# A change to a kernel

A Trainium2 kernel in raw Bass. Each change is traced through the code before it is run; then its result is given, and at the end why.

## The inputs

From the reference program:

~~~python
kernel_name = 'mk_xattn_ffn_d2_seqx_r4_0787e5'
~~~

The reference program's inputs, by name, type and shape:

~~~text
x: float32 [2, 1024, 256]
ctx_1024: float32 [2, 77, 256]
L0_xattn_Wq: float32 [256, 16, 64]
L0_xattn_Wk: float32 [256, 16, 64]
L0_xattn_Wv: float32 [256, 16, 64]
L0_xattn_scale_q: float32 [64]
L0_xattn_scale_k: float32 [64]
L0_xattn_Wo: float32 [16, 64, 256]
L0_xattn_bo: float32 [256]
L0_ffn_router_w: float32 [256, 8]
L0_ffn_w_in: float32 [8, 256, 256]
L0_ffn_b_in: float32 [8, 256]
L0_ffn_w_out: float32 [8, 256, 256]
L0_ffn_b_out: float32 [8, 256]
L1_xattn_W: float32 [256, 512]
L1_xattn_b: float32 [256]
L1_ffn_router_w: float32 [8, 256]
L1_ffn_router_b: float32 [8]
L1_ffn_w1: float32 [8, 1024, 256]
L1_ffn_b1: float32 [8, 1024]
L1_ffn_w2: float32 [8, 256, 1024]
L1_ffn_b2: float32 [8, 256]
~~~

## The kernel

This version passes the check below. Parts that the changes do not touch are left out, as marked.

~~~python
import math
from contextlib import ExitStack
import concourse.bass as bass
from concourse import mybir
F32, F16, I32, U32 = mybir.dt.float32, mybir.dt.float16, mybir.dt.int32, mybir.dt.uint32
ALU = mybir.AluOpType
ACT = mybir.ActivationFunctionType
AX = mybir.AxisListType
P = 128
RSQRT_SEED = 0x5F3759DF
def product(shape):
    r = 1
# ... lines 13 to 25 left out
class LayerNorm:
    def __init__(self, n, sem, region, at, ps, D, tiles):
# ... lines 28 to 30 left out
        self.xT, at = carve(region, at, [2, 2 * D // P, P], F16)
# ... lines 32 to 35 left out
        self.before = n // 2 * tiles
# ... lines 37 to 45 left out
def build(nc, x, ctx_t, wq, wk, wv, scale_q, scale_k, wo, bo, rw0, w_in0, b_in0, w_out0, b_out0,
          cw1_t, cw2_t, cb, rw1_t, rb1, w1_t, b1, w2_t, b2, out):
    T, D = x.shape
    DC = D // P
    NT = T // P
    NB = 2
    L = ctx_t.shape[1] // NB
    DH = scale_q.shape[0]
    HE = wq.shape[1]
    NH = HE // DH
    NP = NH // 2
# ... lines 57 to 59 left out
    E = rw0.shape[1]
# ... lines 61 to 65 left out
    WS = 64.0
# ... lines 67 to 69 left out
    NEG = -3.0e38
# ... lines 71 to 74 left out
    with ExitStack() as ctx:
# ... lines 76 to 78 left out
        def sem(name):
            if name not in sems:
                sems[name] = ctx.enter_context(nc.semaphore(name))
            return sems[name]
# ... lines 83 to 85 left out
        X = sb("x_res", [P, NT, D], F32)
# ... lines 87 to 92 left out
        PSUM = ctx.enter_context(nc.psum_tensor("banks", [P, 8, 512], F32))
        bank = [PSUM[:, i, :] for i in range(8)]
# ... lines 95 to 136 left out
        ident_h = sb("ident_h", [P, P], F16)
        before = sb("before", [P, P], F16)
# ... lines 139 to 142 left out
        first8 = sb("first8", [P, E], F32)
# ... lines 144 to 147 left out
        rws = sb("rws", [P, 2, 2, DC, E], F16)
        rbb = sb("rbb", [P, E], F32)
# ... lines 150 to 158 left out
        heads = sb("heads", [P, max(4 * NH, 2 * max(NSLOTS))], F32)
        mxs = heads[:, 0:NH]
        rq = heads[:, NH:3 * NH].rearrange("p (b h) -> p b h", b=2)
        lg = sb("lg", [P, NT, E], F32)
# ... lines 163 to 168 stand in the diff
        rows_dram = [nc.dram_tensor("normed_rows", [T, 2 * D], F16).ap(),
                     nc.dram_tensor("gated_rows", [T, ROW1 // 2], U32).ap()]
        y_dram = nc.dram_tensor("sorted_y", [NQS[0] * P, D], F32).ap()
        chunks = []
        for dc in range(DC):
            chunks.append((wq[dc * P:(dc + 1) * P, :], wq_h[:, dc, :], wq_l[:, dc, :]))
        chunks.append((cw1_t.rearrange("(c p) n -> p c n", p=P), wc[:, 0, :, :], wc[:, 1, :, :]))
        chunks.append((None, rws[:, 0, :, :, :].rearrange("p a b c -> p (a b c)"),
                       rws[:, 1, :, :, :].rearrange("p a b c -> p (a b c)")))
# ... lines 178 to 187 left out
        for store, src in ((w1s, w1_t), (w2s, w2_t)):
            v = store.rearrange("p (e s n) -> p e s n", s=2, n=per)
            for e in range(E):
                for part in range(per // CH):
                    c = slice(part * CH, (part + 1) * CH)
# ... lines 193 to 225 left out
        for layer, (H, wa, wb, b_s) in enumerate(((H0, wb_in, wb_out, b_in0_s), (H1, w1s, w2s, b1_s))):
# ... lines 227 to 232 left out
            m.xT, at = carve(SLR, 0, [m.XB, 2 * DC, m.SW], F16)
# ... lines 234 to 259 left out
        token_gates = gates[:, :, :].rearrange("p c t -> p (c t)").rearrange("p (t c) -> p t c", c=2)
        behind = route1[:, 1040:1040 + NQS[1]]
        routes = [route0, route1]
        def hot_of(layer):
            return routes[layer][:, 640:640 + NT * E // 2].bitcast(F16).rearrange("p (t e) -> p t e", e=E)
        onehots = [onehot0, onehot1]
        GP = 4
        groups = [(a, min(a + GP, KC)) for a in range(0, KC, GP)]
# ... lines 268 to 275 stand in the diff
        trios = [range(j, min(j + 3, NP)) for j in range(0, NP, 3)]
        def trio_ps(home, j):
            return home[j // 3][:, j % 3 * PW:(j % 3 + 1) * PW]
        k_home, v_home = (bank[3], bank[4], bank[5]), (bank[1], bank[2], bank[6])
        def vw_pair(n):
            return bank[6 + n // 2 % 2].rearrange("p (a d) -> p a d", d=D)
        def vw_at(s):
            return range(VW_STEP * (s - 1), VW_STEP * (s + (s == VW_STEPS - 1))) if 1 <= s < VW_STEPS else ()
        c_ps = [bank[6][:, 0:D], bank[7][:, 0:D]]
        RANKS = bank[7][:, 128:128 + (NT + 1) * E].rearrange("p (t e) -> p t e", e=E)
        FULL = NP // 3
        LAST = slice(FULL * 6, NH)
        def slot_columns(m, j):
            return bank[7 * (j % 2)].bitcast(F16)[:, 0:2 * DC * m.SW].rearrange("p (c t) -> p c t", t=m.SW)
# ... lines 290 to 319 left out
        def _(sp):
# ... lines 321 to 347 left out
            def turn_norm(o, i):
                sp.wait_ge(o.lo, i + 1)
                if i >= 2:
                    sp.wait_ge(sem("logits_done" if o.n else "q_done"), i - 1)
                sp.dma_start(o.xT[:, i % 2], o.rows[:, i % 2, :], transpose=True).then_inc(norm_turned(o, i)[0], 16)
# ... lines 353 to 423 left out
            for t in (slice(0, NT // 2), slice(NT // 2, NT)):
                sp.dma_start(ov[:, t, :], X[:, t, :]).then_inc(sem("residual_out"), 16)
            sp.wait_ge(sem("gates_ready"), 2)
            sp.dma_start(rows_v[1][:, :, D:D + 2].bitcast(F32).rearrange("t p k -> p t k"), token_gates).then_inc(sem("gates_kept"), 16)
# ... lines 428 to 437 left out
        def _(pool):
            g = nc.gpsimd
            chain = [0]
            def link(ins):
                chain[0] += 1
                ins.then_inc(sem("pool_chain"), 1)
                pool.wait_ge(sem("pool_chain"), chain[0])
# ... lines 445 to 454 left out
            link(g.affine_select(out=spread, in_=spread, compare_op=ALU.is_ge, fill=0.0, base=0,
                                 pattern=[[1, NP * P]], channel_multiplier=-DH))
            g.affine_select(out=spread, in_=spread, compare_op=ALU.is_ge, fill=0.0, base=DH - 1,
                            pattern=[[-1, NP * P]], channel_multiplier=DH).then_inc(sem("spread_ready"), 1)
            def x_rstd(g4):
                pool.wait_ge(sem("x_variances"), g4 + 1)
                n = slice(g4 * NT // 4, (g4 + 1) * NT // 4)
                link(g.tensor_tensor(x_rv[:, n, 0], x_mv[:, n, 1], neghalf[:, 0:1].to_broadcast([P, NT // 4]), ALU.pow))
# ... lines 463 to 465 left out
            for t in (ident_h[:, :], ident_f):
                link(g.memset(t, 0.0))
                link(g.affine_select(out=t, in_=t, compare_op=ALU.not_equal, fill=1.0, base=0,
                                     pattern=[[-1, P]], channel_multiplier=1))
# ... lines 470 to 477 left out
            link(g.memset(rounding[:, :, :], 0.0))
            g.memset(rounding[0:1, NT, :], ALMOST_HALF)
            g.iota(iota_s[:, :, :], pattern=[[P, max(NQS)], [0, 2]], base=0, channel_multiplier=0,
# ... lines 481 to 487 stand in the diff
            link(g.iota(tokens[:, :, 1], pattern=[[P, NT]], base=1, channel_multiplier=1,
                        allow_small_or_imprecise_dtypes=True))
            g.iota(iota_r[:, :, :], pattern=[[1, P], [0, 2]], base=0, channel_multiplier=0,
                   allow_small_or_imprecise_dtypes=True).then_inc(sem("consts_ready"), 1)
            def split_lo(k):
                pool.wait_ge(sem("chunk_scaled"), scaled(k))
                g.tensor_tensor(chunks[k][2], staged(k), chunks[k][1], ALU.subtract).then_inc(sem(f"chunk_lo{k % 2}"), 1)
# ... lines 495 to 501 left out
            def norm_lo(o, i):
                pool.wait_ge(o.hi, i + 1)
                r = o.rows[:, i % 2, :]
                g.tensor_tensor(r[:, D:2 * D], o.full32[:, i % 2, :], r[:, 0:D], ALU.subtract).then_inc(o.lo, 1)
            def q_rms(i):
                pool.wait_ge(sem("q_ms"), i + 1)
                v = rq[:, i % 2, :]
                link(g.tensor_tensor(v, v, neghalf[:, 0:1].to_broadcast([P, NH]), ALU.pow))
            def p_rows(i):
                return pb[i % 3][:, 0:NS].rearrange("p (h k) -> p h k", k=L)
            def scale_scores(i):
                pool.wait_ge(sem("scores_shifted"), i + 1)
                g.tensor_tensor(p_rows(i), p_rows(i), rq[:, i % 2, :, None].to_broadcast([P, NH, L]),
                                ALU.mult).then_inc(sem("scores_scaled"), 1)
            def norm_weights(i):
                pool.wait_ge(sem("row_sums"), i + 1)
                g.tensor_tensor(p_rows(i), p_rows(i), rs[:, i % 2, :, None].to_broadcast([P, NH, L]),
# ... lines 519 to 535 left out
            def gather_rows(layer, j):
                m = moes[layer]
                for a in range(m.A):
# ... lines 539 to 547 left out
                    g.indirect_dma_start(
                        out=m.rows[:, j % m.RING, a, :].bitcast((F16, U32)[layer]), out_offset=None,
                        in_=rows_dram[layer],
                        in_offset=bass.IndirectOffsetOnAxis(ap=index[:, q:q + 1], axis=0)).then_inc(
# ... lines 552 to 571 left out
            def gather_y(layer, i, ring):
                n = ring.shape[1]
                for c in range(2):
                    if i >= n:
                        pool.wait_ge(sem(f"y_used{layer}"), 2 * (i - n) + c + 1)
                    g.indirect_dma_start(
                        out=ring[:, i % n, c, :], out_offset=None, in_=y_dram,
                        in_offset=bass.IndirectOffsetOnAxis(ap=slots[:, i, c:c + 1], axis=0)).then_inc(
                        sem(f"y_gathered{layer}_{i % n}"), 16)
            def scatter_y(j):
# ... lines 582 to 587 left out
                g.indirect_dma_start(
                    out=out, out_offset=bass.IndirectOffsetOnAxis(ap=back[:, j:j + 1], axis=0),
                    in_=m.y[:, j % m.YB, 0, :], in_offset=None, compute_op=ALU.add).then_inc(sem("y_scattered"), 16)
# ... lines 591 to 600 left out
        def _(act):
            s_ = nc.scalar
            def split_hi(k):
# ... lines 604 to 606 left out
                s_.activation(chunks[k][1], staged(k), ACT.Copy, scale=WS).then_inc(sem(f"chunk_hi{k % 2}"), 1)
                if by_pool(k):
                    act.wait_ge(sem(f"chunk_hi{k % 2}"), k // 2 + 1)
                    s_.activation(staged(k), staged(k), ACT.Copy, scale=WS).then_inc(sem("chunk_scaled"), 1)
# ... lines 611 to 614 left out
            def norm(o, i):
# ... lines 616 to 622 left out
                s_.activation(o.full32[:, i % 2, :], X[:, i, :], ACT.Identity, bias=r[:, 1:2], scale=r[:, 0:1]).then_inc(
                    o.full, 1)
            def norm_hi(o, i):
# ... lines 626 to 633 left out
                s_.activation(o.rows[:, i % 2, 0:D], o.full32[:, i % 2, :], ACT.Copy).then_inc(o.hi, 1)
# ... lines 635 to 655 left out
            def vw_hi(n):
                act.wait_ge(sem("vw_done"), n + 2)
                b, c = divmod(n, KC)
                s_.activation(vw[:, b, c:c + 2, 0, :], vw_pair(n), ACT.Copy, scale=WS).then_inc(sem("vw_hi"), 1)
            def aggregated(n):
                return min(n + 1, NT) + max(0, n - 2)
            def root(n):
                act.wait_ge(sem("variances"), aggregated(n))
                at = 2 * (n % 2)
                s_.activation(rows2_var[:, at:at + 2], rows2_mv[:, n % 2, :, 1], ACT.Sqrt, bias=ln_eps[:, 0:1],
                              scale=1.0).then_inc(sem("roots"), 1)
            def norm_later(o, i, n):
# ... lines 668 to 671 left out
                s_.activation(o.full32[:, i % 2, :], X[:, i, :], ACT.Identity, bias=rows2_off[:, k:k + 1],
                              scale=rows2_rstd[:, k:k + 1]).then_inc(o.full, 1)
            def columns(o, i, user, earlier=0):
# ... lines 675 to 677 left out
                s_.activation(o.xT[:, i % 2], o.ps, ACT.Copy).then_inc(o.cols, 1)
            def q_hi(i):
# ... lines 680 to 682 left out
                s_.activation(qh, q_ps, ACT.Copy).then_inc(sem("q_hi"), 1)
                if i >= 1:
                    act.wait_ge(sem("ssq_done"), i)
                s_.activation(qsq, q_ps, ACT.Square, scale=1.0 / WS).then_inc(sem("q_sq"), 1)
            def exp(i):
                act.wait_ge(sem("scores_scaled"), i + 1)
                v = pb[i % 3][:, 0:NS]
                s_.activation(v, v, ACT.Exp, scale=1.0 / (WS * WS)).then_inc(sem("exp_done"), 1)
            def pt_hi(i, n):
# ... lines 692 to 695 left out
                s_.activation(pt[:, i % 2, 0, a:b, :], bank[6 + (NG * i + n) % 2][:, 0:(b - a) * P].rearrange(
                    "p (c t) -> p c t", t=P), ACT.Copy, scale=PS).then_inc(sem("pt_hi"), 1)
            for s in range(NT + 9):
# ... lines 699 to 707 left out
                if BY_PE <= s - 7 < NT:
                    columns(ln1, s - 7, "logits_done")
# ... lines 710 to 724 left out
                    pt_hi(s - 4, 0)
                    pt_hi(s - 4, 1)
                if s == 0:
                    k_hi()
# ... lines 729 to 739 stand in the diff
                if j >= 2:
                    act.wait_ge(*up_done(0, j - 1))
                s_.activation(m.xT[:, j % 2], slot_columns(m, j), ACT.Copy).then_inc(sem("slot_cols"), 1)
            def gelu(layer, j):
                v = moes[layer].g[:, j % 2]
                act.wait_ge(sem("h_biased"), made(layer, j + 1))
                s_.activation(v, v, ACT.Gelu_apprx_tanh).then_inc(sem("gelu"), 1)
            def hidden_hi(layer, j):
# ... lines 748 to 752 left out
                s_.activation(m.hh[:, j % 2], v, ACT.Copy).then_inc(sem("h_hi"), 1)
# ... lines 754 to 768 left out
            s_.activation(root_ready[:, :], ln_eps[:, :], ACT.Sqrt)
            for s in range(NT + 7):
                if 0 <= s - 2 < NT + 3:
                    root(s - 2)
                if 0 <= s - 7 < NT:
                    columns(ln3, s - 7, "logits_done", NT)
# ... lines 775 to 785 left out
            def gate(j):
# ... lines 787 to 789 left out
                s_.activation(v, v, ACT.Copy, scale=slot_gates[:, j:j + 1]).then_inc(sem("y_gated"), 1)
# ... lines 791 to 803 left out
        def _(dve):
            v = nc.vector
            chain = [0]
            def link(ins):
                chain[0] += 1
                ins.then_inc(sem("dve_chain"), 1)
                dve.wait_ge(sem("dve_chain"), chain[0])
            v.memset(kbh, 0.0).then_inc(sem("kb_zeroed"), 1)
            v.memset(kbl, 0.0).then_inc(sem("kb_zeroed"), 1)
            def mark(ins):
                chain[0] += 1
                ins.then_inc(sem("dve_chain"), 1)
                return chain[0]
            def x_stats(tiles):
# ... lines 818 to 822 left out
                dve.wait_ge(sem("dve_chain"), made_st)
                for i in tiles:
                    made_mv = mark(v.bn_aggr(x_mv[:, i, :], x_st6[:, i, :]))
                    if i % quarter == quarter - 1:
                        dve.wait_ge(sem("dve_chain"), made_mv)
                        var = x_mv[:, i + 1 - quarter:i + 1, 1]
                        v.tensor_scalar_add(var, var, LN_EPS).then_inc(sem("x_variances"), 1)
            def norm_lo(o, i):
                dve.wait_ge(o.hi, i + 1)
                r = o.rows[:, i % 2, :]
                v.tensor_tensor(r[:, D:2 * D], o.full32[:, i % 2, :], r[:, 0:D], ALU.subtract).then_inc(o.lo, 1)
# ... lines 834 to 849 left out
            for n in range(3):
                link(v.tensor_tensor(t, y, y, ALU.mult))
                link(v.scalar_tensor_tensor(out=t, in0=t, scalar=-0.5, in1=kp, op0=ALU.mult, op1=ALU.mult))
                ins = v.scalar_tensor_tensor(out=y, in0=t, scalar=1.5, in1=y, op0=ALU.add, op1=ALU.mult)
# ... lines 854 to 857 left out
            def k_norm():
# ... lines 859 to 862 left out
                cut = 2 * 3 * NB * L
# ... lines 864 to 874 left out
            def mean_bias():
                dve.wait_ge(sem("cb_loaded"), 32)
                dve.wait_ge(sem("mean_done"), 1)
                v.tensor_tensor(cb_s, vw_pair(0), cb_s, ALU.add).then_inc(sem("ctx_bias_ready"), 1)
# ... lines 879 to 882 left out
            def vw_lo(n):
# ... lines 884 to 886 left out
                v.scalar_tensor_tensor(out=w[:, :, 1, :], in0=vw_pair(n), scalar=WS, in1=w[:, :, 0, :], op0=ALU.mult,
                                       op1=ALU.subtract).then_inc(sem("vw_ready"), 1)
            def k_lo():
                for h in range(2):
                    dve.wait_ge(sem("kb_hi"), h + 1)
                    rows = slice(h * DH, (h + 1) * DH)
                    v.tensor_tensor(kbl[rows, :, :, h, :], kf[rows].rearrange("p j (b k) -> p j b k", b=NB),
                                    kbh[rows, :, :, h, :], ALU.subtract).then_inc(sem("kb_ready"), 1)
            def split_lo(k):
# ... lines 896 to 898 left out
                v.scalar_tensor_tensor(out=chunks[k][2], in0=staged(k), scalar=WS, in1=chunks[k][1],
                                       op0=ALU.mult, op1=ALU.subtract).then_inc(sem(f"chunk_lo{k % 2}"), 1)
            def q_ms(i):
                dve.wait_ge(sem("ssq_done"), i + 1)
                if i >= 6:
                    dve.wait_ge(sem("logits_done"), i - 5)
                if i >= 2:
                    dve.wait_ge(sem("scores_scaled"), i - 1)
                v.tensor_scalar(rq[:, i % 2, :], SSQ, 1.0 / DH, RMS_EPS, ALU.mult, ALU.add).then_inc(sem("q_ms"), 1)
            def shift(i):
# ... lines 909 to 911 left out
                v.tensor_reduce(mxs[:, 0:FULL * 6].rearrange("p (b h) -> p b h", b=FULL), full, axis=AX.X, op=ALU.max)
                link(v.tensor_reduce(mxs[:, LAST], last, axis=AX.X, op=ALU.max))
# ... lines 914 to 918 left out
                v.tensor_tensor(row[:, 0:FULL * 6, :].rearrange("p (b h) k -> p b h k", b=FULL), full,
                                mxs[:, 0:FULL * 6].rearrange("p (b h) -> p b h", b=FULL)[:, :, :, None].to_broadcast(
                                    [P, FULL, 6, L]), ALU.subtract)
                v.tensor_tensor(row[:, LAST, :], last, mxs[:, LAST][:, :, None].to_broadcast([P, NH - FULL * 6, L]),
                                ALU.subtract).then_inc(sem("scores_shifted"), 1)
            def sums(i):
# ... lines 925 to 927 left out
                link(v.tensor_reduce(rs[:, i % 2, :], pb[i % 3][:, 0:NS].rearrange("p (h k) -> p h k", k=L), axis=AX.X,
                                     op=ALU.add))
                v.reciprocal(rs[:, i % 2, :], rs[:, i % 2, :]).then_inc(sem("row_sums"), 1)
            def pt_lo(i, n):
                a, b = groups[n]
                dve.wait_ge(sem("pt_hi"), NG * i + n + 1)
                v.scalar_tensor_tensor(out=pt[:, i % 2, 1, a:b, :], in0=bank[6 + (NG * i + n) % 2][
                    :, 0:(b - a) * P].rearrange("p (c t) -> p c t", t=P), scalar=PS, in1=pt[:, i % 2, 0, a:b, :],
                    op0=ALU.mult, op1=ALU.subtract).then_inc(sem("pt_lo"), 1)
            def q_lo(i):
                dve.wait_ge(sem("q_sq"), i + 1)
                v.tensor_tensor(ql, q_ps, qh, ALU.subtract).then_inc(sem("q_lo"), 1)
            def add_attn(i):
                dve.wait_ge(sem("attn_done"), i + 1)
                dve.wait_ge(ln0.full, i + 1)
# ... lines 943 to 959 stand in the diff
                for n in vw_at(s - 1)[::2]:
                    vw_lo(n)
                if s == VW_STEPS:
                    mean_bias()
# ... lines 964 to 971 left out
                    pt_lo(s - 5, 1)
                if 0 <= s - 4 < LEAD + 1:
                    sums(s - 4)
                if 0 <= s - 5 < NT:
# ... lines 976 to 983 stand in the diff
                    split_lo(0)
                    split_lo(1)
                if 2 <= s < NT:
                    norm_lo(ln0, s)
                if s == 0:
                    norm_lo(ln0, 1)
                if LEAD < s - 3 < NT:
                    sums(s - 3)
# ... lines 992 to 999 left out
                if s == 2:
                    mean()
                if s == 3:
# ... lines 1003 to 1008 stand in the diff
                def cut(n):
# ... lines 1010 to 1062 stand in the diff
                where = where.rearrange("p c t -> p t c")
                rr, qq = (r[:, k:k + NT].bitcast(F16).rearrange("p (t c) -> p t c", c=2) for k in (1280, 1296))
                link(v.tensor_scalar(qq, where, TO_SLOTS, -TO_SLOTS, ALU.add, ALU.add))
                link(v.scalar_tensor_tensor(out=rr, in0=where, scalar=ALMOST_HALF, in1=qq, op0=ALU.add, op1=ALU.subtract))
                def twice(n, count):
                    return iota_r[:, None, 0:n, :].to_broadcast([P, count, n, 2])
                def per_token(w, n):
                    return w[:, :, None, :].to_broadcast([P, w.shape[1], n, 2])
                at_q = r[:, 128:128 + NT * NQ].bitcast(F16).rearrange("p (t q c) -> p t q c", q=NQ, c=2)
                link(v.tensor_tensor(at_q, iota_s[:, None, 0:NQ, :].to_broadcast([P, NT, NQ, 2]), per_token(qq, NQ),
                                     ALU.is_equal))
                v.tensor_tensor(at_q, at_q, per_token(tokens[:, :, :], NQ), ALU.mult).then_inc(sem("places"), 1)
                for half in range(2):
                    n = slice(half * NT // 2, (half + 1) * NT // 2)
                    v.tensor_tensor(onehots[layer][:, n, :, :], twice(P, NT // 2), per_token(rr[:, n, :], P),
                                    ALU.is_equal).then_inc(sem("rows_hot"), 1)
                dve.wait_ge(sem("tokens_done"), layer + 1)
                found, later = bank[6][:, 0:NQ], bank[6][:, NQ:2 * NQ]
                v.tensor_scalar(index[:, 0:NQ], found, -1.0, 0.0, ALU.add, ALU.max).then_inc(sem("routed"), 1)
                if layer == 0:
                    link(v.tensor_scalar(slots[:, :, :], where, ALMOST_HALF, None, ALU.add))
                ge_e = r[:, 1376:1376 + NSLOT * (E - 1)].rearrange("p (s e) -> p s e", e=E - 1)
                link(v.tensor_tensor(ge_e, iota_s[:, 0:NSLOT, 0:1].to_broadcast([P, NSLOT, E - 1]),
                                     ends[:, None, 1:E].to_broadcast([P, NSLOT, E - 1]), ALU.is_ge))
                es = r[:, 1376 + NSLOT * (E - 1):1376 + NSLOT * E]
                link(v.tensor_reduce(es, ge_e, axis=AX.X, op=ALU.add))
                link(v.tensor_copy(expert[:, 0, 0:NSLOT], es))
# ... lines 1090 to 1095 stand in the diff
                    v.tensor_scalar(second, later, 0.0, None, ALU.is_gt)
                    link(v.scalar_tensor_tensor(out=empty, in0=found, scalar=0.0, in1=behind, op0=ALU.is_equal,
                                                op1=ALU.mult))
                    v.tensor_tensor(back, found, empty, ALU.add).then_inc(sem("back_ready"), 1)
            def slot_gate(j):
# ... lines 1101 to 1103 left out
                v.scalar_tensor_tensor(out=slot_gates[:, j:j + 1], in0=pair[:, 1:2], scalar=second[:, j:j + 1],
                                       in1=pair[:, 0:1], op0=ALU.mult, op1=ALU.add).then_inc(sem("slot_gated"), 1)
            def expert_at(j):
                expert_of[j] = dve.value_load(expert[0:1, 0, j:j + 1], min_val=0, max_val=E - 1)
            def slot_weights(j, a):
# ... lines 1109 to 1111 left out
                half = slice(a * m.H // 2, (a + 1) * m.H // 2)
                src = m.wa[:, bass.ds(expert_of[j] * (2 * DC * m.H), 2 * DC * m.H)].rearrange("p (s n) -> p s n", n=m.H)
                v.tensor_copy(w_slot[:, :, half], src[:, :, half]).then_inc(sem("slot_weights"), 1)
            def slot_bias(layer, j):
# ... lines 1116 to 1120 left out
                v.scalar_tensor_tensor(out=m.g[:, j % 2], in0=hidden(m, j), scalar=1.0 / WS,
                                       in1=bias[:, :, None].to_broadcast([P, m.HC, m.SW]),
                                       op0=ALU.mult, op1=ALU.add).then_inc(sem("h_biased"), 1)
            def slot_lo(layer, j):
                m = moes[layer]
                dve.wait_ge(sem("h_hi"), made(layer, j + 1))
                v.tensor_tensor(m.hl[:, j % 2], m.g[:, j % 2], m.hh[:, j % 2], ALU.subtract).then_inc(sem("h_lo"), 1)
            def slot_out(layer, j):
# ... lines 1129 to 1136 left out
                v.scalar_tensor_tensor(out=m.y[:, j % m.YB], in0=slot_banks(m, j), scalar=1.0 / WS,
                                       in1=b2[:, None, :].to_broadcast([P, m.A, D]),
                                       op0=ALU.mult, op1=ALU.add).then_inc(sem("y_ready"), 1)
# ... lines 1140 to 1197 left out
            def add_linear(i):
                dve.wait_ge(ln2.full, i + 1)
                dve.wait_ge(sem("linear_done"), i + 1)
                v.scalar_tensor_tensor(out=X[:, i, :], in0=c_ps[i % 2], scalar=1.0 / WS, in1=X[:, i, :],
                                       op0=ALU.mult, op1=ALU.add).then_inc(sem("linear_added"), 1)
            route(0)
# ... lines 1204 to 1209 stand in the diff
                    dve.wait_ge(sem(f"y_gathered0_{a % NG_BUF}"), 32 * (a // NG_BUF + 1))
                    v.scalar_tensor_tensor(out=X[:, a, :], in0=yg[:, a % NG_BUF, 0, :], scalar=gates[:, 0, a:a + 1],
                                           in1=X[:, a, :], op0=ALU.mult, op1=ALU.add).then_inc(sem("y_used0"), 1)
                if 0 <= b < NT:
                    add_linear(b)
                if 0 <= a < NT:
                    dve.wait_ge(sem("y_used0"), 2 * a + 1)
                    v.scalar_tensor_tensor(out=X[:, a, :], in0=yg[:, a % NG_BUF, 1, :], scalar=gates[:, 1, a:a + 1],
                                           in1=X[:, a, :], op0=ALU.mult, op1=ALU.add).then_inc(sem("y_used0"), 1)
                if 0 <= b < NT:
                    dve.wait_ge(sem("linear_added"), b + 1)
                    stat_b = mark(v.bn_stats(st6[:, ln3.n, :], X[:, b, :]))
                if 0 <= a < NT:
                    dve.wait_ge(sem("y_used0"), 2 * a + 2)
                    stat_a = mark(v.bn_stats(st6[:, ln2.n, :], X[:, a, :]))
                n = s - 2
                if 0 <= n < NT + 3:
# ... lines 1227 to 1231 left out
                    if 0 <= b < NT:
                        dve.wait_ge(sem("dve_chain"), stat_b)
                        v.bn_aggr(own[:, 1, :], st6[:, ln3.n, :]).then_inc(sem("variances"), 1)
                    if 0 <= a < NT:
                        dve.wait_ge(sem("dve_chain"), stat_a)
# ... lines 1237 to 1239 left out
                if 0 <= n < NT + 3:
                    dve.wait_ge(sem("roots"), n + 1)
                    k = 2 * (n % 2)
                    link(v.reciprocal(rows2_rstd[:, k:k + 2], rows2_var[:, k:k + 2]))
# ... lines 1244 to 1251 stand in the diff
        def _(pe):
            t = nc.tensor
            def mm(o, a, b, start, stop):
                return t.matmul(o, a, b, start=start, stop=stop)
            def three(o, ah, al, bh, bl, first, last):
                mm(o, ah, bh, first, False)
                mm(o, ah, bl, False, False)
                return mm(o, al, bh, False, last)
# ... lines 1260 to 1262 left out
            def idle_work(count):
                for _ in range(count):
                    mm(bank[2], ident_h[:, :], wc[:, 0, :, :].rearrange("p a d -> p (a d)"), True, True)
            def projected(home, w, done):
                for js in trios:
                    for j in js:
                        for dc in range(DC):
                            last = mm(trio_ps(home, j), w[:, dc, j * P:(j + 1) * P], ctx_s[:, dc, :],
                                      dc == 0, dc == DC - 1)
                    last.then_inc(sem(done), 1)
            projected(k_home, wk_s, "k_done")
            for j in range(NP):
                if j % 3 == 0:
                    pe.wait_ge(sem("k_sq"), j // 3 + 1)
                last = mm(kq_ps, head_sum[:, j, :], ksq[:, j, :], j == 0, j == NP - 1)
# ... lines 1278 to 1283 left out
            for j in range(NP):
                last = mm(trio_ps(k_home, j), head_spread[:, j, :], k_heads[0:NH, 1, :], True, True)
# ... lines 1286 to 1318 left out
            def q_proj(i):
# ... lines 1320 to 1325 left out
                xT = ln0.xT[:, i % 2]
                for j in range(NP):
                    w = slice(j * P, (j + 1) * P)
                    for dc in range(DC):
                        last = three(q_ps[:, j, :], wq_h[:, dc, w], wq_l[:, dc, w], xT[:, dc, :], xT[:, DC + dc, :],
                                     dc == 0, dc == DC - 1)
                last.then_inc(sem("q_done"), 1)
            def scores(i):
# ... lines 1334 to 1339 left out
                for j in range(NP):
                    kh = kbh[:, j, b].rearrange("p a k -> p (a k)")
                    kl = kbl[:, j, b].rearrange("p a k -> p (a k)")
                    last = three(bank[3 + j // 3][:, PW * (j % 3):PW * (j % 3 + 1)], qh[:, j, :], ql[:, j, :], kh, kl,
# ... lines 1344 to 1346 left out
                    last = mm(SSQ[:, 2 * j:2 * j + 2], qsq[:, j, :], head_sum[:, 0, 0:2], True, True)
                last.then_inc(sem("ssq_done"), 1)
            def weights_t(i, n):
# ... lines 1350 to 1357 left out
                for c in range(a, b):
                    last = t.transpose(bank[6 + (NG * i + n) % 2][:, (c - a) * P:(c - a + 1) * P],
                                       pb[i % 3][:, c * P:(c + 1) * P], ident_f)
                last.then_inc(sem("weights_tr"), 1)
            def attn(i):
# ... lines 1363 to 1366 left out
                for c in range(KC):
                    last = three(o_ps, pt[:, i % 2, 0, c, :], pt[:, i % 2, 1, c, :], vw[:, b, c, 0, :], vw[:, b, c, 1, :],
                                 c == 0, c == KC - 1)
                last.then_inc(sem("attn_done"), 1)
            def logits(layer, o, i):
                if o.n == 1 and i < BY_PE:
                    pe.wait_ge(*norm_turned(o, i))
                else:
                    pe.wait_ge(o.cols, i + 1 - (BY_PE if o.n == 1 else 0))
# ... lines 1376 to 1390 stand in the diff
                    weights_t(s - 5, 0)
                    weights_t(s - 5, 1)
                if BY_PE <= s - 7 < NT:
                    pe.wait_ge(sem("attn_added"), min(NT, s - 5))
# ... lines 1395 to 1399 left out
                if 0 <= s - 8 < NT:
                    logits(0, ln1, s - 8)
# ... lines 1402 to 1412 left out
            def route(layer):
                r = routes[layer]
                hot = hot_of(layer)
# ... lines 1416 to 1419 left out
                mm(RANKS, ones[:, :], rounding[:, :, :], True, False)
                pe.wait_ge(sem("hot"), layer + 1)
                mm(RANKS[:, 0:NT, :], before[:, :], hot, False, False)
                for i in range(NT):
                    last = mm(RANKS[:, i + 1:NT + 1, :], ones[:, :], hot[:, i:i + 1, :].to_broadcast([P, NT - i, E]),
# ... lines 1425 to 1429 left out
                for i in range(NT):
                    if i % (NT // 2) == 0:
                        pe.wait_ge(sem("rows_hot"), 2 * layer + i // (NT // 2) + 1)
                    for c in (1, 0):
                        if layer == 1 and c == 1:
                            last = mm(bank[6][:, 0:2 * NQ].rearrange("p (a q) -> p a q", a=2), onehots[layer][:, i, :, c],
# ... lines 1436 to 1453 left out
            def slot_up_first(j):
# ... lines 1455 to 1461 left out
                xT, ps = m.xT[:, j % 2], hidden(m, j)
# ... lines 1463 to 1468 left out
            def slot_up_last(j):
# ... lines 1470 to 1475 left out
                xT, ps = m.xT[:, j % m.XB], hidden(m, j)
# ... lines 1477 to 1523 left out
            def linear(i):
# ... lines 1525 to 1527 left out
                xT = ln2.xT[:, i % 2]
# ... lines 1529 to 1546 left out
def kernel(**inputs):
# ... lines 1548 to 1551 left out
    D = a["x"].shape[-1]
    P_ = 128
    E = a["L0_ffn_b_in"].shape[0]
# ... lines 1555 to 1593 left out
~~~

## The check

Each version is built for the chip and then run in the instruction-level simulator with its race detector on. The run must end, and the outputs must be finite and agree with the reference within bounds. A version can fail by a data race, a semaphore race, a deadlock, NaN or inf, wrong values, a read of memory that it has not written, or a refusal by the build. The simulator fills memory that was never written with NaN and refuses most reads of bytes that still belong to an earlier tile.

## Change 1, to the kernel above

~~~diff
--- before.py
+++ after.py
@@ -163,6 +163,7 @@
         gates = sb("gates", [P, 2, NT], F32)
         slots = sb("slots", [P, NT, 2], U32)
         index = sb("index", [P, max(NQS)], U32)
+        rb_halves = index[:, 0:E].bitcast(F16).rearrange("p (n e) -> p n e", n=2)
         back = lg[:, :, :].rearrange("p t e -> p (t e)")[:, 0:NQS[1]].bitcast(U32)
         expert = heads[:, 0:2 * max(NSLOTS)].bitcast(I32).rearrange("p (a s) -> p a s", a=2)
         ROW1 = 2 * D + 4
@@ -268,8 +269,18 @@
         NG = len(groups)
         score_banks = PSUM[:, 3:6, 0:6 * L].rearrange("p b (h k) -> p b h k", k=L)
         SSQ = bank[5][:, 320:320 + NH]
-        LOG = [bank[5][:, 384 + E * i:384 + E * (i + 1)] for i in range(NT)]
-        LOG1 = [bank[4][:, 400:400 + E], bank[5][:, 400:400 + E]]
+        SHARED = 10
+        def log_home(layer, i):
+            if i < SHARED:
+                return bank[(5, 2)[layer]][:, 384 + E * i:384 + E * (i + 1)]
+            return bank[((1, 2, 3, 4, 1, 2), (3, 3, 4, 5, 2, 3))[layer][i - SHARED]][:, 400 + E * (i % 2):400 + E * (i % 2 + 1)]
+        def read_before(layer, i):
+            return NT * layer + (SHARED + 1 if i == NT - 2 else SHARED + 2)
+        def tops_at(layer, s):
+            if layer == 0:
+                return range(3 * (s - NT - 2), min(NT, 3 * (s - NT - 1))) if s >= NT + 2 else ()
+            return {NT + 2: range(0, 3), NT + 3: range(3, 6), NT + 4: range(6, 10), NT + 5: range(10, 12),
+                    NT + 6: range(12, 14), NT + 7: range(14, 15), NT + 8: range(15, 16)}.get(s, ())
         q_ps = PSUM[:, 1:3, :].rearrange("p b (j t) -> p (b j) t", t=P)
         o_ps = bank[0][:, 0:D]
         kq_ps = bank[0][0:NH, 0:NB * L]
@@ -481,7 +492,7 @@
                    allow_small_or_imprecise_dtypes=True)
             link(g.affine_select(out=before[:, :], in_=ones[:, :], compare_op=ALU.is_gt, fill=0.0, base=0,
                                  pattern=[[1, P]], channel_multiplier=-1))
-            link(g.iota(first8[:, :], pattern=[[-1, E]], base=E, channel_multiplier=0,
+            link(g.iota(first8[:, :], pattern=[[1, E]], base=0, channel_multiplier=0,
                         allow_small_or_imprecise_dtypes=True))
             link(g.iota(tokens[:, :, 0], pattern=[[P, NT]], base=1, channel_multiplier=1,
                         allow_small_or_imprecise_dtypes=True))
@@ -729,11 +740,10 @@
                 if 2 <= s < PRE:
                     split_hi(s)
             def route(layer):
-                act.wait_ge(sem("route_shift"), 2 * layer + 1)
+                act.wait_ge(sem("route_shift"), layer + 1)
                 r = routes[layer]
-                s_.activation(r[:, 7 * P:7 * P + NT * E], r[:, 0:NT * E], ACT.Exp).then_inc(sem("route_exp"), 1)
-                act.wait_ge(sem("route_shift"), 2 * layer + 2)
-                s_.activation(r[:, 1104:1104 + NT], r[:, 1152:1152 + NT], ACT.Exp).then_inc(sem("route_exp"), 1)
+                s_.activation(r[:, 7 * P:7 * P + NT * E], r[:, 0:NT * E], ACT.Exp, scale=1.0 / WS).then_inc(
+                    sem("route_exp"), 1)
             def slot_cols(layer, j):
                 m = moes[layer]
                 act.wait_ge(sem("slot_tr"), made(layer, j + 1))
@@ -943,17 +953,17 @@
                 v.scalar_tensor_tensor(out=X[:, i, :], in0=o_ps, scalar=1.0 / (WS * PS), in1=X[:, i, :],
                                        op0=ALU.mult, op1=ALU.add).then_inc(sem("attn_added"), 1)
                 dve.wait_ge(sem("attn_added"), i + 1)
-            def logits(layer, i):
-                dve.wait_ge(sem("logits_done"), NT * layer + i + 1)
-                if layer == 0:
-                    n = slice(0, NT - 1) if i == NT - 2 else slice(i, NT)
-                    v.tensor_scalar(lg[:, n, :], bank[5][:, 384:384 + NT * E].rearrange(
-                        "p (t e) -> p t e", e=E)[:, n, :], 1.0 / WS, None, ALU.mult).then_inc(sem("logits_read"), 1)
-                else:
-                    if i == 0:
-                        dve.wait_ge(sem("rb_loaded"), 16)
-                    v.scalar_tensor_tensor(out=lg[:, i, :], in0=LOG1[i % 2], scalar=1.0 / WS, in1=rbb[:, :],
-                                           op0=ALU.mult, op1=ALU.add).then_inc(sem("logits_read"), 1)
+            def ranked_of(layer):
+                return routes[layer][:, 3 * P:3 * P + NT * E].bitcast(U32).rearrange("p (t e) -> p t e", e=E)
+            def tops(layer, tiles):
+                for i in tiles:
+                    dve.wait_ge(sem("logits_done"), NT * layer + (SHARED if i < SHARED else i + 1))
+                    sorted_at = mark(v.max(out=lg[:, i, :], in_=log_home(layer, i)))
+                if tiles:
+                    dve.wait_ge(sem("dve_chain"), sorted_at)
+                for i in tiles:
+                    v.max_index(out=ranked_of(layer)[:, i, :], in_max=lg[:, i, :], in_values=log_home(layer, i)).then_inc(
+                        sem("logits_read"), 1)
             for s in range(NT + 9):
                 if 0 <= s - 2 < NT:
                     q_lo(s - 2)
@@ -976,8 +986,8 @@
                     pt_lo(s - 5, 2)
                 if 0 <= s - 2 < NT:
                     q_ms(s - 2)
-                if NT - 2 <= s - 8 < NT:
-                    logits(0, s - 8)
+                if s >= NT + 6:
+                    tops(0, tops_at(0, s))
                 if 0 <= s - 2 < NT:
                     shift(s - 2)
                 if s == 0:
@@ -1003,6 +1013,8 @@
                     split_lo(3)
                 if 0 <= s - 6 < NT and (PRE + s - 6) % 2:
                     split_lo(PRE + s - 6)
+                if s < NT + 6:
+                    tops(0, tops_at(0, s))
             def route(layer):
                 r = routes[layer]
                 NQ, NSLOT = NQS[layer], NSLOTS[layer]
@@ -1010,53 +1022,46 @@
                     return r[:, n * P:n * P + NT * E]
                 def te(a):
                     return a.rearrange("p (t e) -> p t e", e=E)
-                ex, m1, m2, best = cut(0), r[:, 1024:1024 + NT], r[:, 1152:1152 + NT], r[:, 1088:1088 + NT]
-                oh = [cut(1), cut(2)]
-                cand, masked = cut(3), cut(4)
+                ex = cut(0)
+                both = r[:, P:3 * P].rearrange("p (c n) -> p c n", c=2)
+                pos = cut(3)
                 hot = hot_of(layer)
                 counts = r[:, 1216:1216 + 64]
-                dve.wait_ge(sem("logits_read"), 2 + NT * layer)
+                dve.wait_ge(sem("logits_read"), NT * (layer + 1))
                 if layer == 0:
                     dve.wait_ge(sem("consts_ready"), 1)
-                cur = lg[:, :, :]
-                f8 = first8[:, None, :].to_broadcast([P, NT, E])
-                def all_experts(m):
-                    return m[:, :, None].to_broadcast([P, NT, E])
-                link(v.tensor_reduce(m1, cur, axis=AX.X, op=ALU.max))
-                v.tensor_tensor(te(ex), cur, all_experts(m1), ALU.subtract).then_inc(sem("route_shift"), 1)
-                dve.wait_ge(sem("route_shift"), 2 * layer + 1)
-                link(v.scalar_tensor_tensor(out=te(cand), in0=te(ex), scalar=0.0, in1=f8, op0=ALU.is_equal, op1=ALU.mult))
-                link(v.tensor_reduce(best, te(cand), axis=AX.X, op=ALU.max))
-                link(v.tensor_tensor(te(oh[0]), f8, all_experts(best), ALU.is_equal))
-                link(v.scalar_tensor_tensor(out=masked, in0=oh[0], scalar=NEG, in1=ex, op0=ALU.mult, op1=ALU.add))
-                v.tensor_reduce(m2, te(masked), axis=AX.X, op=ALU.max).then_inc(sem("route_shift"), 1)
-                dve.wait_ge(sem("route_shift"), 2 * layer + 2)
-                link(v.tensor_tensor(te(cand), te(masked), all_experts(m2), ALU.is_equal))
-                link(v.tensor_tensor(te(cand), te(cand), f8, ALU.mult))
-                link(v.tensor_reduce(best, te(cand), axis=AX.X, op=ALU.max))
-                link(v.tensor_tensor(te(oh[1]), f8, all_experts(best), ALU.is_equal))
-                v.tensor_tensor(hot.rearrange("p t e -> p (t e)"), oh[0], oh[1], ALU.add).then_inc(sem("hot"), 1)
+                ranks = ranked_of(layer)[:, :, 0:2].rearrange("p t c -> p c t")
+                for c in range(2):
+                    chosen = v.tensor_tensor(te(both[:, c, :]), ranks[:, c, :, None].to_broadcast([P, NT, E]),
+                                             first8[:, None, :].to_broadcast([P, NT, E]), ALU.is_equal)
+                    if c:
+                        link(chosen)
+                v.tensor_tensor(hot.rearrange("p t e -> p (t e)"), both[:, 0, :], both[:, 1, :], ALU.add).then_inc(
+                    sem("hot"), 1)
+                v.tensor_tensor(te(ex), lg[:, :, :], lg[:, :, 0:1].to_broadcast([P, NT, E]), ALU.subtract).then_inc(
+                    sem("route_shift"), 1)
                 padded, ends = counts[:, 0:E], counts[:, 16:16 + E + 1]
                 base = ends[:, 0:E]
                 sums = counts[:, 48:64]
                 v.memset(ends[:, 0:1], -ALMOST_HALF)
-                dve.wait_ge(sem("route_exp"), 2 * layer + 2)
-                link(v.tensor_reduce(sums, te(cut(7)), axis=AX.X, op=ALU.add))
-                second_exp = r[:, 1104:1104 + NT]
-                if layer == 0:
-                    link(v.reciprocal(gates[:, 0, :], sums))
-                    v.tensor_tensor(gates[:, 1, :], gates[:, 0, :], second_exp, ALU.mult).then_inc(sem("gates_ready"), 1)
-                else:
-                    link(v.reciprocal(token_gates[:, :, 0], sums))
-                    v.scalar_tensor_tensor(out=token_gates[:, :, 1], in0=second_exp, scalar=-1.0,
-                                           in1=token_gates[:, :, 0], op0=ALU.add, op1=ALU.mult).then_inc(
-                        sem("gates_ready"), 1)
+                def gates_of():
+                    dve.wait_ge(sem("route_exp"), layer + 1)
+                    link(v.tensor_reduce(sums, te(cut(7)), axis=AX.X, op=ALU.add))
+                    second_exp = te(cut(7))[:, :, 1]
+                    if layer == 0:
+                        link(v.reciprocal(gates[:, 0, :], sums))
+                        v.tensor_tensor(gates[:, 1, :], gates[:, 0, :], second_exp, ALU.mult).then_inc(sem("gates_ready"), 1)
+                    else:
+                        link(v.reciprocal(token_gates[:, :, 0], sums))
+                        v.scalar_tensor_tensor(out=token_gates[:, :, 1], in0=second_exp, scalar=-1.0,
+                                               in1=token_gates[:, :, 0], op0=ALU.add, op1=ALU.mult).then_inc(
+                            sem("gates_ready"), 1)
+                if layer == 1:
+                    gates_of()
                 dve.wait_ge(sem("counts_done"), layer + 1)
                 link(v.tensor_scalar(padded, RANKS[:, NT, :], TO_SLOTS, -TO_SLOTS, ALU.add, ALU.add))
                 link(v.tensor_tensor_scan(ends[:, 1:E + 1], ones8[:, :], padded, -ALMOST_HALF, ALU.mult, ALU.add))
-                pos = cand
                 link(v.tensor_tensor(te(pos), RANKS[:, 0:NT, :], base[:, None, :].to_broadcast([P, NT, E]), ALU.add))
-                both = r[:, P:3 * P].rearrange("p (c n) -> p c n", c=2)
                 link(v.tensor_tensor(both, both, pos[:, None, :].to_broadcast([P, 2, NT * E]), ALU.mult))
                 where = r[:, 768:768 + 2 * NT].rearrange("p (c t) -> p c t", c=2)
                 link(v.tensor_reduce(where, both.rearrange("p c (t e) -> p c t e", e=E), axis=AX.X, op=ALU.add))
@@ -1090,6 +1095,8 @@
                 v.tensor_scalar(expert[:, 1, 0:NSLOT], es, float(2 * DC * moes[layer].H), None, ALU.mult).then_inc(
                     sem("routed"), 1)
                 dve.wait_ge(sem("routed"), 2 * (layer + 1))
+                if layer == 0:
+                    gates_of()
                 if layer == 1:
                     empty = r[:, 1344:1344 + NQ]
                     dve.wait_ge(sem("behind_ready"), 1)
@@ -1204,6 +1211,10 @@
             slots_of_first()
             for k in range(NCH - LATE, NCH):
                 split_lo(k)
+            dve.wait_ge(sem("rb_loaded"), 16)
+            link(v.tensor_scalar(rb_halves[:, 0, :], rbb[:, :], WS, None, ALU.mult))
+            link(v.scalar_tensor_tensor(out=rb_halves[:, 1, :], in0=rbb[:, :], scalar=WS, in1=rb_halves[:, 0, :],
+                                        op0=ALU.mult, op1=ALU.subtract))
             for s in range(NT + 9):
                 a, b = s - 2, s - 5
                 if 0 <= a < NT:
@@ -1244,8 +1255,7 @@
                     v.scalar_tensor_tensor(out=rows2_off[:, k:k + 2], in0=own[:, :, 0], scalar=-1.0,
                                            in1=rows2_rstd[:, k:k + 2], op0=ALU.mult, op1=ALU.mult).then_inc(
                         sem("offsets"), 1)
-                if 0 <= s - 9 < NT:
-                    logits(1, s - 9)
+                tops(1, tops_at(1, s))
             route(1)
             slots_of_last()
         @block.tensor
@@ -1376,15 +1386,18 @@
                 if i == 0:
                     pe.wait_ge(sem("chunk_lo0"), PRE // 2)
                     pe.wait_ge(sem("chunk_lo1"), PRE // 2)
-                if layer == 1 and i >= 2:
-                    pe.wait_ge(sem("logits_read"), 2 + i - 1)
-                if layer == 0 and i == NT - 1:
-                    pe.wait_ge(sem("logits_read"), 1)
+                if i >= NT - 2:
+                    pe.wait_ge(sem("logits_read"), read_before(layer, i))
+                if layer == 1 and i == 0:
+                    pe.wait_ge(sem("y_used0"), 1)
                 if layer == 0:
                     pe.wait_ge(sem("scores_shifted"), min(NT, i + 6))
+                home = log_home(layer, i)
+                for n in range(2 * layer):
+                    mm(home, ident_h[:, :], rb_halves[:, n, :], n == 0, False)
                 for dc in range(DC):
-                    last = three(LOG1[i % 2] if layer else LOG[i], o.xT[:, i % 2, dc, :], o.xT[:, i % 2, DC + dc, :], rws[:, 0, layer, dc, :],
-                                 rws[:, 1, layer, dc, :], dc == 0, dc == DC - 1)
+                    last = three(home, o.xT[:, i % 2, dc, :], o.xT[:, i % 2, DC + dc, :], rws[:, 0, layer, dc, :],
+                                 rws[:, 1, layer, dc, :], dc == 0 and layer == 0, dc == DC - 1)
                 last.then_inc(sem("logits_done"), 1)
             for s in range(NT + 9):
                 if 0 <= s - 5 < LEAD:
~~~

### Trace

1. Hunks in order.
- `rb_halves`: an F16 view of the first E words of `index`.
- `LOG`/`LOG1` become `log_home`, `read_before` and `tops_at`, over banks 5,1,2,3,4 (layer 0) and 2,3,4,5 (layer 1).
- `first8`: from E..1 to 0..E-1.
- ACT `route`: one exp, with `scale=1.0 / WS`; waits on `route_shift` and increments of `route_exp` drop to one per layer.
- DVE `logits` becomes `tops`, writing `lg` and `ranked_of` (route words 384:512); `logits_read` now counts tiles.
- Two call-site hunks in the attention loop.
- `route`: masks come from ranks; `gates_of` moves for layer 0.
- Layer 1 prologue: `rb_halves` is written.
- Layer 1 loop: `tops(1, ...)`.
- PE `logits`: new waits, two bias matmuls, new homes.

2. Shapes. The old `bank[5][:, 384:384 + NT * E]` must fit 512 columns. Indices 14 and 15 of the new six-entry tuples make NT=16, and `v.max` with an 8-wide output gives E=8. SSQ sits at 320.

3. Layer 0 homes. Tiles 0..9 are bank 5, columns 384..463. Tiles 10,11,12,13,14,15 are banks 1,2,3,4,1,2 at 400 or 408. Could tile 10 hit live queries in banks 1,2? PE waits `scores_shifted` at `min(NT, i + 6)`=16 for tile 10. `shift(15)` follows `q_lo(15)` on DVE at s=17, and `q_lo` waited on `q_sq`, so the ACT reads are over too. Score reads in banks 3,4 also end with that count. Closed.

4. Layer 0 bank sharing between a read and a later write. `tops_at(0)` gives s=18: 0..2; 19: 3..5; 20: 6..8; 21: 9..11; 22: 12..14; 23: 15; 24: empty. All 16 are covered once. Reads of bank 5 wait for `logits_done` ≥ 10, and no later tile is in bank 5. `q_ms` and the PE logits still alternate through the untouched `logits_done` i-5 wait and the `scores_shifted` wait. Tile 14 writes bank 1 after `logits_read` ≥ 11, so tile 10 has been read. Tile 15 writes bank 2 after ≥ 12, so tile 11 has been read. The increment sits on `max_index`, the second reader. Closed.

5. Is there a wait cycle in layer 0? DVE at s=21 needs `logits_done` 12, issued by PE at s=19. PE tile 14 at s=22 needs the reads of DVE s=21. DVE s=22 needs 15 (PE s=22), the same dependency as the old `logits(0, 14)`. s=23 needs 16, and PE tile 15 needs only 12 reads. No printed cycle.

6. Layer 1 homes. Tiles 0..9 are bank 2; tiles 10..15 are banks 3,3,4,5,2,3. Reads: s=18: 0..2; 19: 3..5; 20: 6..9; 21: 10,11; 22: 12,13; 23: 14; 24: 15. The loop runs to s=24, so all are covered. Tile 14 waits `logits_read` ≥ 27: the ten tiles of bank 2 and tile 10 have been read. Tile 15 waits ≥ 28, so tiles 10 and 11 have been read.

7. Tiles 10 and 11 share bank 3. DVE waits only 27 before `v.max` of tile 10; can PE be writing tile 11 then? The Trainium skill (PSUM page) says a TensorE write beside a VectorE read in one bank and quadrant collides even at disjoint columns. Another order must exist. DVE at s=20 ran `add_linear(15)`, which waited `linear_done` ≥ 16. ACT's `columns(ln3, s-7)` puts tile 11 at s=18, so its logits fit PE s=19. The analogous ln2 pipeline puts `linear(15)` at s=20. The skill's TensorE page says MATMULs complete in program order, so `linear_done` 16 then covers tile 11. The PE loop lines are left out, so this rests on stage numbering. Tiles 12 (PE s=20) and 13 (s=21) each have a bank of their own, just where that order runs out. It closes on this reading.

8. Start of layer 1. Bank 2 may hold layer 0 slot results. `pe.wait_ge(sem("y_used0"), 1)` comes after `slots_of_first()` on DVE, so those reads are over. The same count follows both `link`s on `rb_halves`, so PE reads written bytes. `index` was read by the layer 0 gathers, consumed by the slots before this point. `route(1)` rewrites it only after `logits_done` 32, behind the last bias matmul. Closed.

9. Bias arithmetic. `rb_halves[0]`=fp16(64·rb) and the second half is the remainder. The identity stationary gives 64·rb in each row. `start` is true for n==0 only, then `dc == 0 and layer == 0` is false, so the products accumulate. F16 by F16 operands are legal, and N=8 fits one bank.

10. `tops` operands. `max` reads 8 PSUM values and writes 8 sorted to `lg`. `max_index` reads `lg` (SBUF) and one PSUM input and writes U32. `dve.wait_ge(sem("dve_chain"), sorted_at)` orders `lg` before its use; DVE is FIFO, so earlier tiles are covered. The skill says one PSUM tensor input per VectorE instruction, with the index pair exempt, so it is legal.

11. `route` values. Ranks 0,1 against `first8`=0..7 give one-hot masks; U32 is converted to fp32 exactly. `pos` is the same region as the ranks, but is written after `link(chosen)`. `ex` = sorted minus largest, in units of WS; exp with 1/WS restores it. The sum over eight sorted terms equals the old sum, and word 1 is the second exp. Waits: `route_shift` layer+1 against one increment, `route_exp` likewise. Counts match.

12. Layer 0 `gates_of` runs after `routed`. It reads words 896..1023. Between, DVE writes `where` 768..799, `at_q` from 128 with 16·NQ words, counts 1216.., `rr`/`qq` 1280.. and 1376... NQ is not printed; with NQ ≤ 40 `at_q` ends before `where`, as it already had to. `sums` (1264..1279) is written only then. The printed waiter, SP with `gates_ready` ≥ 2, belongs to layer 1, where `gates_of` stays early.

13. `lg` reuse: layer 1 `max` overwrites it after route(0) has read it. `back` overlays `lg` late in route(1), after `ex` and links. Closed.

14. Unseen lines. `ranked_of(0)` now writes route0 from s=18 and `ranked_of(1)` from s=18 of the later loop; the storage of both is left out, so an overlap with live data cannot be checked. `idle_work` writes all of bank 2, and its call sites are left out. ln3's bank is also left out; the layer 1 homes avoid banks 0 and 1. None of these shows a fault in print.

15. Weighing. No printed line gives a wrong value, a short count or a cycle. The riskiest access is the read of tile 10 in bank 3 beside the write of tile 11, closed by `dve.wait_ge(sem("linear_done"), i + 1)` at i=15. The remaining danger is a data race through route storage or bank 2. The forecast is a pass.

Verdict before the run: it passes the check (chance of passing: 74 in 100).

### Result

The version failed with a data race.

~~~text
PsumBankConflict: PSUM bank conflict (core 0): DVE READ(banks) and the earlier PE WRITE(banks) both use PSUM bank 3, partitions 0-31, and nothing orders them: the earlier instruction is PE instruction #3374 and engine DVE is only synchronized with PE instructions through #3366.
Prior Instruction I-13086 :  PE Matmult out=[dt.float32@banks_set+1944:[[4096, 128], [1, 8]]] in=[dt.float16@rws_set+24:[[64, 128], [1, 8]], dt.float16@wb_region_set+9088:[[16384, 128], [1, 128]]] start_tensor_calc=False stop_tensor_calc=True tile_size=(128, 128) tile_position=(0, 0)  update:S[logits_done]++1
Current Instruction I-5845 : DVE Max wait:S[logits_done]>=27 out=[dt.float32@lg_set+80:[[128, 128], [1, 8]]] in=[dt.float32@banks_set+1936:[[4096, 128], [1, 8]]]  update:S[dve_chain]++1
~~~

## Trying a fix

Offsets 1936 and 1944 are 3*512+400 and 3*512+408: layer 1 tiles 10 and 11, both put in bank 3 by the tuple `(3, 3, 4, 5, 2, 3)`. The DVE Max waits for `logits_done` >= 27, tile 10 only. PE #3374 is the last matmul of tile 11; DVE is ordered through #3366, eight earlier, and a tile takes two bias matmuls plus six products. So step 7's `linear_done` argument, resting on left-out PE lines, does not hold. The faulty line is the wait with `i + 1` in `tops`. Reading tile 10 needs tile 11 finished, count 28. That same `tops` call waits for 28 for tile 11 anyway, so raising the first wait needs no new bank. Tiles 14 and 15 already wait for the reads of their banks; layer 0 pairs likewise.

~~~diff
--- before.py
+++ after.py
@@ -958,5 +958,5 @@
             def tops(layer, tiles):
                 for i in tiles:
-                    dve.wait_ge(sem("logits_done"), NT * layer + (SHARED if i < SHARED else i + 1))
+                    dve.wait_ge(sem("logits_done"), NT * layer + (SHARED if i < SHARED else max(i + 1, SHARED + 2)))
                     sorted_at = mark(v.max(out=lg[:, i, :], in_=log_home(layer, i)))
                 if tiles:
~~~

Tile 10 is now read after count 28, behind tile 11's last matmul, and tile 15 enters bank 3 only after `logits_read` 28. No cycle arises: in both layers tiles 10 and 11 are sorted in one call, which already needed count 12 or 28 before any `max_index` of that call. Tiles 12 to 15 keep their counts. The remaining risk is a later fault hidden by this one, in `route(1)` or in left-out storage. Chance of passing: 84 in 100.

The patched version passed the check.

The run confirms that making tile 10's read wait for tile 11 removes the race and adds no deadlock; the patched version was not run on a chip. It cures the fault and keeps the change. The new wait also raises tile 10's count in layer 0 from 11 to 12, where banks 1 and 2 already separate the pair. That is surplus order.

## Why change 1 failed

The deciding rule is on the Trainium skill's PSUM page: guard PSUM by bank and quadrant, not by address. Before the change, layer 1 alternated `LOG1` between banks 4 and 5, and PE's wait for `2 + i - 1` reads kept each bank to one tile until it was read. On a chip an overlap would matter: the skill measured `PSUM_COLLISION` and wrong read data even at disjoint columns.

The trace in hindsight. Step 7 failed. It found the exact pair, quoted the rule and the 27, then closed the suspicion with "`linear_done` 16 then covers tile 11". That assumed that `linear(15)` is issued after tile 11's logits, from guessed stage numbers in a PE loop that is not printed. The message shows that nothing DVE had waited for reached tile 11's last matmul.

The printed code held the warning. `dve.wait_ge(sem("logits_done"), ...)` is the wait written for this read, and it was one short of what bank 3 needs. Bank 5 of layer 0 and bank 2 of layer 1 are protected by waiting for all `SHARED` tiles; bank 3's pair had no such treatment until the patched version. An unprinted order should not have outweighed that.

Step 15 repeated the error by naming `linear_done` as the closing line, and placed the remaining danger in route storage or bank 2. Its claim that no printed line gives a short count was also false. Step 6's counts for tiles 14 and 15 hold.

To carry over. When several matmul groups are packed into one PSUM bank and quadrant, check that a read of any of them is ordered after the last write there that can be issued before the read is done, not just for its own columns; do not let an order inferred from unprinted loop stages replace a missing semaphore count.
